# A change to a kernel

A Trainium2 kernel in Tile. Each change is traced through the code before it is run; then its result is given, and at the end why.

## The reference

~~~python
import numpy as np
import jax
import jax.numpy as jnp
def _softmax(x, axis=-1):
    return jax.nn.softmax(x, axis=axis)
def _gelu(x):
    return jax.nn.gelu(x, approximate=True)
def _silu(x):
    return jax.nn.silu(x)
def _sigmoid(x):
    return jax.nn.sigmoid(x)
def _layernorm(x, axis=-1, eps=1e-5):
    m = jnp.mean(x, axis=axis, keepdims=True)
    v = jnp.var(x, axis=axis, keepdims=True)
    return (x - m) / jnp.sqrt(v + eps)
def _scatter_add(tgt, idx, src, axis=0):
    return tgt.at[idx].add(src)
def _segment_sum(src, seg, n):
    return jax.ops.segment_sum(src, seg, n)
kernel_name = 'mk_adj_seq_d2_adj_512_3ed22e'
def setup_inputs(seed: int = 0):
    np.random.seed(seed)
    _w = jnp.asarray
    def _rec_inputs():
        import jax
        import jax.numpy as jnp
        _gk = jax.random.key(seed)
        x = 7.22e-05 + 1 * jax.random.normal(jax.random.fold_in(_gk, 1), (64, 256, 512), jnp.float32)
        _a = jax.random.bernoulli(jax.random.fold_in(_gk, 2), 0.03125, (64, 256, 256))
        _a = jnp.logical_or(_a, jnp.swapaxes(_a, -1, -2))
        _a = jnp.logical_or(_a, jnp.eye(256, dtype=bool))
        _af = _a.astype(jnp.float32)
        adj = _af
        return x, adj
    x, adj = _rec_inputs()
    def _L0_gnn_setup():
        import jax, jax.numpy as jnp
        import numpy as np
        BS, N, H = (8, 2048, 512)
        NEG_INF = -1000000000.0
        LEAKY_SLOPE = 0.01
        key = jax.random.key(seed)
        ks = jax.random.split(key, 8)
        feats = jax.random.normal(ks[0], (BS, N, H), dtype=jnp.float32)
        adj = jax.random.randint(ks[1], (BS, N, N), 0, 2).astype(jnp.float32)
        adj = jnp.maximum(adj, jnp.eye(N, dtype=jnp.float32)[None])
        s = 1.0 / np.sqrt(H)
        return {'feats': feats, 'adj_mat': adj, 'fc_w': jax.random.normal(ks[2], (H, H), dtype=jnp.float32) * s, 'fc_b': jax.random.normal(ks[3], (H,), dtype=jnp.float32) * s, 'q_w': jax.random.normal(ks[4], (1, H), dtype=jnp.float32) * s, 'q_b': jax.random.normal(ks[5], (1,), dtype=jnp.float32) * s, 'k_w': jax.random.normal(ks[6], (1, H), dtype=jnp.float32) * s, 'k_b': jax.random.normal(ks[7], (1,), dtype=jnp.float32) * s}
    _L0_gnn_all = _L0_gnn_setup()
    _L0_gnn_in = {k: v for k, v in _L0_gnn_all.items() if k in ('fc_w', 'fc_b', 'q_w', 'q_b', 'k_w', 'k_b', )}
    del _L0_gnn_all
    def _L1_gnn_setup():
        import jax, jax.numpy as jnp
        import numpy as np
        NUM_HEADS = 8
        EPS = 1e-09
        key = jax.random.key(seed)
        ks = jax.random.split(key, 8)
        B, N, D = (2, 2048, 512)
        s = 1.0 / np.sqrt(D)
        x = jax.random.normal(ks[0], (B, N, D), dtype=jnp.float32)
        adjacency = jax.random.uniform(ks[1], (B, N, N), dtype=jnp.float32)
        W_q = jax.random.normal(ks[2], (D, D), dtype=jnp.float32) * s
        W_k = jax.random.normal(ks[3], (D, D), dtype=jnp.float32) * s
        W_v = jax.random.normal(ks[4], (D, D), dtype=jnp.float32) * s
        b_q = jnp.zeros((D,), jnp.float32)
        b_k = jnp.zeros((D,), jnp.float32)
        b_v = jnp.zeros((D,), jnp.float32)
        w_g = jax.random.normal(ks[5], (2 * D,), dtype=jnp.float32) * (1.0 / np.sqrt(2 * D))
        b_g = jnp.zeros((), jnp.float32)
        return {'x': x, 'adjacency': adjacency, 'W_q': W_q, 'b_q': b_q, 'W_k': W_k, 'b_k': b_k, 'W_v': W_v, 'b_v': b_v, 'w_g': w_g, 'b_g': b_g}
    _L1_gnn_all = _L1_gnn_setup()
    _L1_gnn_in = {k: v for k, v in _L1_gnn_all.items() if k in ('W_q', 'b_q', 'W_k', 'b_k', 'W_v', 'b_v', 'w_g', 'b_g', )}
    del _L1_gnn_all
    return {
        "x": x,
        "adj": adj,
        "L0_gnn_fc_w": _L0_gnn_in["fc_w"],
        "L0_gnn_fc_b": _L0_gnn_in["fc_b"],
        "L0_gnn_q_w": _L0_gnn_in["q_w"],
        "L0_gnn_q_b": _L0_gnn_in["q_b"],
        "L0_gnn_k_w": _L0_gnn_in["k_w"],
        "L0_gnn_k_b": _L0_gnn_in["k_b"],
        "L1_gnn_W_q": _L1_gnn_in["W_q"],
        "L1_gnn_b_q": _L1_gnn_in["b_q"],
        "L1_gnn_W_k": _L1_gnn_in["W_k"],
        "L1_gnn_b_k": _L1_gnn_in["b_k"],
        "L1_gnn_W_v": _L1_gnn_in["W_v"],
        "L1_gnn_b_v": _L1_gnn_in["b_v"],
        "L1_gnn_w_g": _L1_gnn_in["w_g"],
        "L1_gnn_b_g": _L1_gnn_in["b_g"],
    }
def reference(x, adj, L0_gnn_fc_w, L0_gnn_fc_b, L0_gnn_q_w, L0_gnn_q_b, L0_gnn_k_w, L0_gnn_k_b, L1_gnn_W_q, L1_gnn_b_q, L1_gnn_W_k, L1_gnn_b_k, L1_gnn_W_v, L1_gnn_b_v, L1_gnn_w_g, L1_gnn_b_g):
    import jax
    import jax.numpy as jnp
    def _L0_gnn_ref(feats, adj_mat, fc_w, fc_b, q_w, q_b, k_w, k_b):
        import jax, jax.numpy as jnp
        import numpy as np
        BS, N, H = (8, 2048, 512)
        NEG_INF = -1000000000.0
        LEAKY_SLOPE = 0.01
        feat_proj = jnp.einsum('bnh,oh->bno', feats, fc_w) + fc_b
        q = jnp.einsum('bnh,oh->bno', feat_proj, q_w) + q_b
        k = jnp.einsum('bnh,oh->bno', feat_proj, k_w) + k_b
        logits = q + jnp.swapaxes(k, 2, 1)
        masked = logits + (1.0 - adj_mat) * NEG_INF
        masked = jnp.where(masked >= 0, masked, LEAKY_SLOPE * masked)
        atten = jax.nn.softmax(masked, axis=-1)
        out = jnp.einsum('bnm,bmh->bnh', atten, feat_proj)
        return out + feats
    def _L1_gnn_ref(x, adjacency, W_q, b_q, W_k, b_k, W_v, b_v, w_g, b_g):
        import jax, jax.numpy as jnp
        import numpy as np
        NUM_HEADS = 8
        EPS = 1e-09
        B, N, D = x.shape
        H = NUM_HEADS
        hd = D // H
        Q = (x @ W_q + b_q).reshape(B, N, H, hd)
        K = (x @ W_k + b_k).reshape(B, N, H, hd)
        V = (x @ W_v + b_v).reshape(B, N, H, hd)
        scores = jnp.einsum('bihd,bjhd->bhij', Q, K) / jnp.sqrt(jnp.float32(hd))
        a = x @ w_g[:D]
        c = x @ w_g[D:]
        soul_bias = a[:, :, None] + c[:, None, :] + b_g
        scores = scores + (soul_bias + jnp.log(adjacency + EPS))[:, None, :, :]
        attn = jax.nn.softmax(scores, axis=-1)
        out = jnp.einsum('bhij,bjhd->bihd', attn, V).reshape(B, N, D)
        return out + x
    x = _L0_gnn_ref(x, adj, L0_gnn_fc_w, L0_gnn_fc_b, L0_gnn_q_w, L0_gnn_q_b, L0_gnn_k_w, L0_gnn_k_b)
    x = _L1_gnn_ref(x, adj, L1_gnn_W_q, L1_gnn_b_q, L1_gnn_W_k, L1_gnn_b_k, L1_gnn_W_v, L1_gnn_b_v, L1_gnn_w_g, L1_gnn_b_g)
    return x
~~~

## The kernel

This version passes the check below. Parts that the changes do not touch are left out, as marked.

~~~python
from contextlib import ExitStack
import concourse.bass as bass
import concourse.tile as tile
from concourse import act_sets
from concourse import mybir
from concourse.bass import ts
from concourse.masks import make_identity
from concourse._compat import with_exitstack
F32 = mybir.dt.float32
I32 = mybir.dt.int32
AF = mybir.ActivationFunctionType
ALU = mybir.AluOpType
AX = mybir.AxisListType
ENGINES = {getattr(mybir.EngineType, e) for e in ("PE", "DVE", "Activation", "Pool", "SP")}
P = 128
# ... lines 16 to 38 left out
):
    nc = tc.nc
    NB, N, D = x.shape
    NH = 8
    HD = D // NH
    B = 32
    RS = P // 4
    NC = D // P
    TPG = N // P
    GP = 2
    T = GP * TPG
    TOK = GP * N
    NG = NB // GP
    SCALE = 1.0 / HD**0.5
    HALF = D // 2
# ... lines 54 to 56 left out
    const = ctx.enter_context(tc.tile_pool(name="const", bufs=1))
    both = [i for i, a in enumerate(act_sets.SETS) if a.name == "natural_log_exp_and_others"]
# ... lines 59 to 69 left out
    def column(src, tag, pool=const, q=nc.sync):
# ... lines 71 to 73 left out
    def row(src, tag, pool=const):
# ... lines 75 to 85 left out
            pt = psum.tile([P, 512], F32, tag="bank", name=f"pfc_{hc}")
# ... lines 87 to 94 left out
    recip0 = const.tile([P, NG, T], F32, tag="recip0", name="recip0")
    recip1 = const.tile([P, NR, GP, NC, N // B], F32, tag="recip1", name="recip1")
    def fast():
        main = ExitStack()
        with main:
            one = main.enter_context(tc.tile_pool(name="one", bufs=1))
            wts = main.enter_context(tc.tile_pool(name="wts", bufs=1))
            two = main.enter_context(tc.tile_pool(name="two", bufs=2))
            four = main.enter_context(tc.tile_pool(name="four", bufs=4))
            eight = main.enter_context(tc.tile_pool(name="eight", bufs=8))
            ps = main.enter_context(
                tc.tile_pool(name="ps", bufs=8, space=bass.MemoryType.PSUM)
            )
            def bank(name):
                return ps.tile([P, 512], F32, tag="bank", name=name)
            dram = main.enter_context(
                tc.tile_pool(name="dram", bufs=2, space=bass.MemoryType.DRAM)
            )
            drams = main.enter_context(
                tc.tile_pool(name="drams", bufs=4, space=bass.MemoryType.DRAM)
            )
            def load_adj(g):
                a_sb = one.tile([P, TPG, GP * N // B, B], F32, tag="adj", name=f"adj_{g}")
                src = af[ts(g, TOK), :].rearrange(
# ... lines 119 to 123 left out
            def load_x(g):
# ... lines 125 to 136 left out
            fc_nat = one.tile([P, T, D], F32, tag="xT", name="fc_nat")
# ... lines 138 to 181 left out
            def constant():
                both = two.tile([P, NC], F32, tag="c", name="qk_col")
# ... lines 184 to 187 left out
                pk = bank("pk")
# ... lines 189 to 195 left out
            def constants_of_projections():
                pc = bank("pc")[:, 0:HALF]
                for c in range(NC):
                    for n, (w, o) in enumerate(((wq_sb, 0), (wq_sb, 1), (wv_sb, 0), (wv_sb, 1))):
                        nc.tensor.matmul(
# ... lines 201 to 203 left out
                            skip_group_check=True,
                        )
                rows = two.tile([P, HALF], F32, tag="xt", name="pc_rows")
                nc.scalar.copy(rows, pc)
                def add():
                    pt = bank("pct")
                    for m in range(2):
                        nc.tensor.transpose(pt[:, ts(m, P)], rows[:, ts(m, P)], ident)
                    cols = pt[:, 0 : 2 * P].rearrange("p (m n r) -> p n m r", m=2, r=RS)
                    for n, col in enumerate((bq_col, bq_col, bv_col, bv_col)):
                        half = col[:, ts(n % 2, 2)]
                        nc.vector.tensor_tensor(half, half, cols[:, n, :, 0], ALU.add)
                    nc.vector.tensor_tensor(bv_col, bv_col, fcb_col, ALU.add)
# ... lines 217 to 229 left out
            def blocks_of_tokens(xT, name):
                b11, b12, b21, b22 = (block(xT, f, k) for f, k in ((0, 0), (0, 1), (1, 0), (1, 1)))
                s = one.tile([P, 4, 2, N], F32, tag="tb", name=name)
                sums = ((b12, b11), (b22, s[:, 0]), (b22, b12), (b21, s[:, 1]))
                def issue(n):
                    nc.vector.tensor_tensor(s[:, n], *sums[n], ALU.subtract)
                return {1: b11, 2: b21, 3: b22, 4: s[:, 3], 5: s[:, 0], 6: s[:, 1], 7: s[:, 2]}, issue
            def blocks_of_x1(xp, name):
# ... lines 238 to 244 left out
                s = one.tile([P, 4, TPG * HALF], F32, tag="tb", name=name)
# ... lines 246 to 248 left out
                xc = one.tile([P, 3, TPG * HALF], F32, tag="xT", name=f"{name}_c")
                def issue(n):
                    nc.vector.tensor_tensor(t[n], *sums[n], ALU.subtract)
                def copy(n):
                    nc.scalar.copy(place(xc[:, n]), (given[0], given[2], given[3])[n])
# ... lines 254 to 259 left out
                return blocks, copies, issue, copy
            class Product:
                def __init__(self, name, a, b, out, rows, bias=None):
                    self.name, self.a, self.b, self.out = name, a, b, out
                    self.rows, self.bias = rows, bias
                def add(self, n, dst, start):
                    a, b = a_w[self.a][n], self.b[n]
                    l, r = (b, a) if self.rows else (a, b)
                    for m in range(2):
                        for k in range(2):
                            o, lk, rk = dst[:, m], l[:, k], r[:, k]
                            if len(rk.shape) == 3:
                                o = o.rearrange("p (t n) -> p t n", t=TPG)
                            elif len(rk.shape) == 4:
                                o = o.rearrange("p (t a m) -> p t a m", t=TPG, m=B)
                            nc.tensor.matmul(
                                o, lhsT=lk[:, ts(m, P)] if len(lk.shape) == 2 else lk[:, m], rhs=rk,
                                start=(start and m == 0 and k == 0), stop=(m == 1 and k == 1),
                                skip_group_check=True,
                            )
                def fresh(self, n):
                    dst = bank(f"{self.name}_{n}").rearrange("p (m k) -> p m k", m=2)
                    self.add(n, dst, True)
                    return dst
                def read(self, dst, src, o):
                    if self.bias is None:
                        nc.scalar.copy(dst, src)
                        return
                    for m in range(2):
                        nc.scalar.activation(
                            dst[:, m], src[:, m], AF.Identity,
                            bias=self.bias[:, 2 * o + m : 2 * o + m + 1],
                        )
                def keep(self, src, o, n):
                    s = four.tile([P, 2, HALF], F32, tag="s", name=f"{self.name}_s{n}")
                    self.read(s, src, o)
                    return s
                def sum(self, o, k, src, s):
                    nc.vector.tensor_tensor(self.out(o, k), src, s, ALU.add)
                def p1(self):
                    self.r = self.fresh(1)
                def keep_1(self):
                    self.s1 = self.keep(self.r, 0, 1)
                def p2(self):
                    self.r1 = self.fresh(2)
                def sum_00(self):
                    self.sum(0, 0, self.r1, self.s1)
                def p6(self):
                    self.add(6, self.r, False)
                    self.s2 = self.keep(self.r, 1, 2)
                def p7(self):
                    self.r2 = self.fresh(7)
                def p5(self):
                    self.add(5, self.r, False)
                    self.s4 = self.keep(self.r, 1, 4)
                def sum_11(self):
                    self.sum(1, 1, self.r2, self.s4)
                def p3(self):
                    self.add(3, self.r, False)
                    self.read(self.out(0, 1), self.r, 0)
                def p4(self):
                    self.add(4, self.r2, False)
                def sum_10(self):
                    self.sum(1, 0, self.r2, self.s2)
            class Mixed(Product):
                def __init__(self, name, a, b, out, r):
                    super().__init__(name, a, b, out, True)
                    self.recip = r
                def keep(self, src, o, n):
                    k = n // 4
                    s = four.tile([P, 2, HALF], F32, tag="s", name=f"{self.name}_s{n}")
                    for m in range(2):
                        nc.scalar.mul(s[:, m], src[:, m], self.recip[:, TPG * k + m : TPG * k + m + 1])
                    nc.gpsimd.tensor_tensor(s, s, self.out(o, k), ALU.add)
                    return s
                def sum(self, o, k, src, s):
                    dst = self.out(o, k)
                    for m in range(2):
                        nc.vector.scalar_tensor_tensor(
                            dst[:, m], src[:, m], self.recip[:, TPG * k + m : TPG * k + m + 1],
                            s[:, m], ALU.mult, ALU.add,
                        )
                def p3(self):
                    self.r3 = self.fresh(3)
                def add_01(self):
# ... lines 345 to 350 stand in the diff
                    out=junk, in0=src, in1=w_row, scale=1.0, scalar=init,
                    op0=ALU.mult, op1=ALU.add, accum_out=dst,
                )
            v_all = one.tile([P, T, D], F32, tag="v", name="v")
            q_cols = const.tile([P, B], F32, tag="q_cols", name="q_cols")
            nc.gpsimd.memset(q_cols, 0.0)
            ALL = 2 * NC * N // B + TOK // B
            class Group:
                older = None
                def __init__(self, g):
                    self.g = g
                    self.k = two.tile([P, T], F32, tag="k", name=f"k_{g}")
                    self.q = q_cols
                def load_adj(self):
                    self.a = load_adj(self.g)
                def load_x(self):
                    self.x = load_x(self.g)
                def dot_k(self, t):
                    dot_rows(
                        self.x[:, t, :], wk_row, kqc if self.g == 0 else 0.0,
                        self.k[:, t : t + 1], f"jk_{self.g}_{t}",
                    )
                def dot_q(self, t):
                    dot_rows(
                        self.x[:, t, :], wq_row, 0.0, self.q[:, t : t + 1], f"jq_{self.g}_{t}"
                    )
                def adjt(self, mask=False):
                    g = self.g
                    self.am = two.tile([P, TPG, GP, N], F32, tag="am", name=f"am_{g}")
                    self.e0 = one.tile([P, TPG, GP, N], F32, tag="e0", name=f"e0_{g}")
                    flat = "p j g i -> p (j g i)"
                    am, e0 = self.am.rearrange(flat), self.e0.rearrange(flat)
                    nc.vector.transpose(am, self.a.rearrange("p j b c -> p (j b c)"))
                    if mask:
                        nc.vector.tensor_scalar(e0, am, 1.0, 1e9, ALU.subtract, ALU.mult)
                def mask(self):
                    flat = "p j g i -> p (j g i)"
                    am, e0 = self.am.rearrange(flat), self.e0.rearrange(flat)
                    nc.scalar.activation(e0, am, AF.Identity, bias=minus)
                    nc.scalar.activation(e0, e0, AF.Identity, bias=kqc, scale=1e9)
                def add_eps(self):
                    am = self.am.rearrange("p j g i -> p (j g i)")
                    nc.scalar.activation(am, am, AF.Identity, bias=eps)
                def queries(self):
                    pt = bank(f"qrow_{self.g}")
# ... lines 396 to 400 left out
                    self.qrow = one.tile([P, TOK], F32, tag="qrow", name=f"qrow_{self.g}")
                    nc.scalar.copy(self.qrow, pt)
                def turn_q(self):
                    self.qt = two.tile([P, B], F32, tag="qt", name=f"qt_{self.g}")
                    nc.vector.transpose(self.qt, self.q)
                def spread(self):
                    q = dram.tile([B, P // B, B], F32, tag="q", name=f"q_{self.g}")
                    nc.sync.dma_start(q.rearrange("t a r -> a t r"), self.qt)
                    self.qrow = one.tile([P, TOK], F32, tag="qrow", name=f"qrow_{self.g}")
                    nc.sync.dma_start(
                        self.qrow,
                        q[0:T].rearrange("t a r -> (t a r)").unsqueeze(0).to_broadcast([P, TOK]),
                    )
                def weights(self, jc):
                    for gr in range(GP):
                        self.logits(jc, gr)
                    self.leaky(jc)
                def logits(self, jc, gr):
                    t = gr * TPG + jc
                    eg = self.e0[:, jc, gr]
                    nc.vector.scalar_tensor_tensor(
                        eg, self.qrow[:, ts(gr, N)], self.k[:, t : t + 1], eg, ALU.add, ALU.add
                    )
                def leaky(self, jc):
# ... lines 425 to 434 stand in the diff
                        self.parts_all = two.tile(
                            [P, ALL], F32, tag="part", name=f"part0_{self.g}"
                        )
                    else:
                        self.parts_all = self.older.part_all
                    nc.vector.transpose(self.es0t, self.es0)
                def part_0(self):
                    nc.vector.tensor_reduce(
                        self.parts_all[:, ALL - TOK // B : ALL],
                        self.es0t.rearrange("p (m c) -> p m c", c=B), AX.X, ALU.add,
                    )
                def recip(self):
                    lo = ALL - TOK // B
                    first = lo if self.older is None else 0
                    all_sums = bank(f"rc_{self.g}")[:, 0:ALL]
                    nc.tensor.matmul(
                        all_sums[:, first:ALL], lhsT=every, rhs=self.parts_all[:, first:ALL],
                        start=True, stop=True,
                    )
# ... lines 454 to 456 left out
                    tot = one.tile([P, T], F32, tag="tot0", name=f"tot0_{self.g}")
                    for q in range(P // B):
                        rows = slice(q * B, (q + 1) * B)
                        nc.scalar.copy(
                            tot[rows, :], pt[rows, :].rearrange("p (t q) -> p q t", q=P // B)[:, q]
                        )
                    nc.vector.reciprocal(recip0[:, self.g, :], tot)
                def sums(self):
                    sm = bank(f"sm0_{self.g}")[:, 0:P]
                    for jc in range(TPG):
                        for t in range(T):
                            gr, ic = divmod(t, TPG)
                            nc.tensor.matmul(
                                sm[ts(t, RS), :], lhsT=ones[:, 0, :], rhs=self.e0[:, jc, gr, ts(ic, P)],
                                start=(jc == 0), stop=(jc == TPG - 1), tile_position=(0, t * RS),
                            )
                    self.sms = one.tile([P, P], F32, tag="oTs", name=f"sms_{self.g}")
                    nc.scalar.copy(self.sms, sm)
                def recip_of_sums(self):
                    pt = bank(f"rc_{self.g}")[:, 0:P]
                    nc.tensor.transpose(pt, self.sms, ident)
# ... lines 478 to 505 stand in the diff
                    fp = v_all
                    for t in range(T):
                        pt = bank(f"xTp_{g}_{t}")
                        for c in range(NC):
                            nc.tensor.transpose(pt[:, ts(c, P)], self.x[:, t, ts(c, P)], ident)
                        nc.vector.tensor_copy(
                            xT[:, :, ts(t, P)], pt.rearrange("p (c n) -> p c n", c=NC)
                        )
                        if t == 0:
                            spread_rows(rows_qk)
                    fcT = transposed_weights(fc_nat, wts, ps, nc.scalar.copy)
                    for t in range(T):
                        self.dot_q(t)
                    def product(t):
                        pp = bank(f"fp_{g}_{t}")
                        for c in range(NC):
                            nc.tensor.matmul(
                                pp, lhsT=xT[:, c, ts(t, P)], rhs=fcT[:, c, :],
                                start=(c == 0), stop=(c == NC - 1),
                            )
                        nc.scalar.copy(fp[:, t, :], pp)
# ... lines 527 to 529 left out
                    for t in range(T):
                        self.dot_k(t)
                    self.adjt(True)
# ... lines 533 to 535 left out
                    self.add_eps()
# ... lines 537 to 546 left out
                    self.begin()
                    sums = blocks_of_weights(wv_sb, "v") + blocks_of_weights(fcT, "fc")
                    for t in range(T):
                        gr, ic = divmod(t, TPG)
                        po = bank(f"x1p_{g}_{t}")
                        for j in range(TPG):
                            nc.tensor.matmul(
                                po, lhsT=self.e0[:, j, gr, ts(ic, P)], rhs=fp[:, gr * TPG + j, :],
# ... lines 555 to 558 left out
                        nc.vector.scalar_tensor_tensor(
                            self.x[:, t, :], po, recip0[:, g, t : t + 1], self.x[:, t, :],
                            ALU.mult, ALU.add,
# ... lines 562 to 565 left out
                def begin(self):
                    g = self.g
                    def to(dst):
                        return lambda o, k: block(dst, o, k)
                    def to_v(o, k):
                        return self.v[:, TPG * k : TPG * (k + 1), o * HALF : (o + 1) * HALF]
                    self.d = {}
                    self.e, self.esum, self.oTs, self.sms1, self.osb = {}, {}, {}, {}, {}
                    self.x1T = one.tile([P, 2, GP, TPG * HALF], F32, tag="x1T", name=f"x1T_{g}")
                    self.c = two.tile([P, T], F32, tag="c", name=f"c_{g}")
                    self.qT = one.tile([P, NC, TOK], F32, tag="qT", name=f"qT_{g}")
                    self.kT = one.tile([P, NC, TOK], F32, tag="kT", name=f"kT_{g}")
                    self.v = v_all
                    b, c, self.xsum, self.copy = blocks_of_x1(self.x1T, f"t1b_{g}")
                    self.pv = Product(f"pv_{g}", "v", c, to_v, True)
                    self.pq = Product(f"pq_{g}", "q", b, to(self.qT), False, bq_col)
                    self.pk = Product(f"pk_{g}", "k", b, to(self.kT), False)
                def turn_x(self, o, k):
                    x1 = self.x[:, TPG * k : TPG * (k + 1), o * HALF : (o + 1) * HALF]
                    xt = two.tile([P, TPG * HALF], F32, tag="xt", name=f"xt_{self.g}_{o}{k}")
                    nc.vector.transpose(
                        xt.rearrange("p (q n m) -> p n q m", q=P // B, m=B), x1
                    )
                    self.xt = xt
                def put(self, o, k):
                    d = drams.tile([P, TPG * HALF], F32, tag="x1", name=f"xd_{self.g}_{o}{k}")
                    nc.sync.dma_start(d, self.xt)
                    self.d[o, k] = d
                def fetch(self, o, k):
                    src = self.d[o, k].rearrange("(a r) (q n) -> q r a n", r=B, q=P // B)
                    dst = self.x1T[:, o, k].rearrange("(q r) (a n) -> q r a n", r=B, a=P // B)
# ... lines 597 to 610 left out
                def keys(self, t):
# ... lines 612 to 614 left out
                def residual(self, gr):
# ... lines 616 to 626 left out
                def turn_residual(self, gr):
# ... lines 628 to 632 left out
                def scores(self, u):
# ... lines 634 to 656 left out
                def factor(self, u, jc):
# ... lines 658 to 662 left out
                def both(self, u):
                    self.esum[u] = one.tile([P, 2, 2, N], F32, tag="es", name=f"es_{self.g}_{u}")
                    nc.vector.tensor_tensor(self.esum[u], self.e[u, 0], self.e[u, 1], ALU.add)
                def attend(self, gr):
                    g = self.g
                    tag = "adj" if g == NG - 1 and gr == 0 else "oTs"
                    self.oTs[gr] = one.tile([P, 2, 512], F32, tag=tag, name=f"oTs_{g}_{gr}")
# ... lines 670 to 684 left out
                def est(self, u):
# ... lines 686 to 692 left out
                def part_of(self, u):
# ... lines 694 to 697 left out
                def totals_0(self):
                    half = NC * N // B // 2
# ... lines 700 to 706 left out
                def ratios_0(self):
# ... lines 708 to 716 left out
                def ratios(self, gr):
# ... lines 718 to 724 left out
                def sums_of_e(self, gr):
                    g = self.g
                    sm = bank(f"sm_{g}_{gr}")[:, 0:N]
                    for hg in range(2):
                        for jc in range(TPG):
                            for n in range(4):
                                nc.tensor.matmul(
# ... lines 732 to 734 left out
                                    tile_position=(0, n * RS), skip_group_check=True,
                                )
                    self.sms1[gr] = two.tile([P, N], F32, tag="xt", name=f"sms1_{g}_{gr}")
                    nc.scalar.copy(self.sms1[gr], sm)
                def turn(self, gr):
                    g = self.g
                    self.osb[gr] = one.tile([P, NC * N], F32, tag="osb", name=f"osb_{g}_{gr}")
                    nc.vector.transpose(self.osb[gr], self.oTs[gr].rearrange("p a i -> p (a i)"))
                def ratios_r(self, gr):
                    g, nb = self.g, N // B
                    rc = two.tile([P, 2, nb], F32, tag="rc", name=f"rc_{g}_{gr}")
# ... lines 746 to 754 left out
                def divide(self, gr):
# ... lines 756 to 763 left out
                def complete(self, gr):
                    nc.vector.tensor_tensor(self.xb[gr], self.osb[gr], self.xb[gr], ALU.add)
                    self.osb[gr] = self.xb[gr]
                def ratios_t(self, gr):
                    self.st = one.tile([P, N], F32, tag="es", name=f"st_{self.g}_{gr}")
                    nc.vector.transpose(self.st, self.sms1[gr])
                def finish(self, gr, hg):
                    g, nb = self.g, N // B
                    if hg == 0:
                        self.osb[gr] = one.tile(
                            [P, NC * N], F32, tag=("e0", "osb")[gr], name=f"osb_{g}_{gr}"
# ... lines 775 to 778 left out
                    nc.vector.transpose(o, self.oTs[gr][:, hg, :])
# ... lines 780 to 782 left out
                    nc.vector.tensor_tensor(o, o, self.xb[gr][:, ts(hg, 512)], ALU.add)
                    if hg == 1:
                        self.store(gr, gr == 0)
                def store(self, gr, last=False):
                    queues = 2 * (nc.sync, nc.scalar) if last else 4 * (nc.sync,)
                    dst = of[ts(self.g * GP + gr, N), :].rearrange(
                        "(b r) (n q c) -> q r n b c", r=B, q=P // B, c=B
                    )
                    src = self.osb[gr].rearrange("p (n b c) -> p n b c", n=NC, c=B)
                    for q in range(P // B):
                        queues[q].dma_start(dst[q], src[q * B : (q + 1) * B])
            def in_range(lo, hi, name):
                n0, n1 = (hi - lo) * T, (hi - lo) * GP * NC * N // B
                ok = one.tile([P, n0 + n1], F32, tag="junk", name=f"ok_{name}")
                for src, a, b in ((recip0[:, lo:hi].rearrange("p g t -> p (g t)"), 0, n0),
                                  (recip1[:, (lo + 1) % NR : (lo + 1) % NR + hi - lo].rearrange(
                                      "p g a h b -> p (g a h b)"), n0, n0 + n1)):
                    nc.vector.tensor_scalar(ok[:, a:b], src, R_LOW, None, ALU.is_ge)
                    nc.vector.scalar_tensor_tensor(
                        ok[:, a:b], src, R_HIGH, ok[:, a:b], ALU.is_le, ALU.mult
                    )
                okp = const.tile([P, 1], F32, tag=f"okp_{name}", name=f"okp_{name}")
                nc.vector.tensor_reduce(okp, ok, AX.X, ALU.min)
                if "all" in checked:
                    nc.vector.tensor_tensor(okp, okp, checked["all"], ALU.min)
                checked["all"] = okp
            FIRST = """
                F.features_first
                F.pq.p1 F.pq.keep_1 F.copy:0 F.pk.p1 F.pk.keep_1 F.pv.p1 F.pv.keep_1 F.keys:2 F.keys:3
                F.xsum:0 F.keys:0 F.xsum:1 F.keys:1 X.load_x X.load_adj F.xsum:2 F.pq.p6
                F.pq.p7 F.pq.p2 F.pq.sum_00 F.xsum:3 X.dot_q:0 X.dot_q:1
                F.pq.p5 F.pk.p6 F.pq.sum_11 F.pq.p3 X.dot_q:2 X.dot_q:3 X.turn_q X.spread
                F.pq.p4 F.pq.sum_10 F.copy:1 F.copy:2 X.adjt X.dot_k:0 X.dot_k:1
                F.pk.p7 F.pk.p5 F.pk.sum_11 F.residual:0 X.dot_k:2 F.pk.p2 F.pk.sum_00 X.dot_k:3
                F.turn_residual:0 F.pk.p3 F.pk.p4 F.pk.sum_10 X.mask X.add_eps
                F.pv.p6 F.pv.p7 X.logits:0:0 X.logits:0:1 X.logits:1:0 X.leaky:0 X.logits:1:1
# ... lines 819 to 845 stand in the diff
                A.part_of:3 F.pv.p6 F.scores:2 F.scores:3 F.scores:0 F.scores:1 F.pv.p7
                A.totals:1 F.pv.p5 F.pv.p3 F.residual:1 F.factor:2:0 F.factor:2:1
                F.factor:3:0 F.factor:3:1 F.factor:0:0 F.factor:0:1 F.factor:1:0 F.pv.sum_11
                A.ratios:1 F.factor:1:1 A.divide:1 A.complete:1 A.store:1 F.turn_residual:1
                F.sums_of_e:1 F.sums_of_e:0 F.attend:1 F.ratios_t:1 F.ratios_r:1
                F.ratios_t:0 F.ratios_r:0 F.pv.p2 check_ranges F.pv.sum_00 F.pv.p4
                turn_checked F.finish:1:0 F.pv.sum_10 F.finish:1:1 F.attend:0 flag_ready
                F.finish:0:0 F.finish:0:1
            """
            def check_ranges():
                in_range(NG - NCHECK, NG, "last")
            def turn_checked():
                checked["row"] = bank("pok")[0:1, 0:P]
                nc.tensor.transpose(checked["row"], checked["all"], ident)
            def flag_ready():
                oks = one.tile([1, 2], F32, tag="oks", name="oks")
                nc.vector.tensor_reduce(oks[:, 0:1], checked["row"], AX.X, ALU.min)
                nc.vector.tensor_copy(flag, oks[:, 0:1])
            checked = {}
            def step(d, a, f, n, own):
                f.older = d
                groups = {"D": d, "A": a, "F": f, "X": n}
                pieces = (FIRST if a is None else STEP).split()
                if n is None:
                    pieces = pieces[: pieces.index("F.pk.p4") + 1] + LAST.split()
# ... lines 871 to 882 left out
            with tc.manual_schedule(engines=ENGINES):
                f = Group(0)
                f.x, f.a = x_0, adj_0
                warm = bank("warm")
# ... lines 887 to 892 left out
                for g in range(NG):
                    n = Group(g + 1) if g + 1 < NG else None
                    def check():
                        if d is not None and d.g % NCHECK == 1:
                            in_range(max(d.g + 1 - NCHECK, 0), d.g + 1, f"{d.g}")
                    own = {
                        "check": check, "check_ranges": check_ranges, "turn_checked": turn_checked,
# ... lines 900 to 903 left out
    def general(pool):
        w = dict(
            fcb_row=row(fc_b, "fcb_row", pool), bv_row=row(b_v, "bv_row", pool),
            wga_row=row(w_g[0:D], "wga_row", pool), wgc_row=row(w_g[D : 2 * D], "gwgc_row", pool),
# ... lines 908 to 914 left out
        with tc.tile_pool(name="gwps", bufs=2, space=bass.MemoryType.PSUM) as wps:
            fcT = transposed_weights(fc_nat, pool, wps, nc.vector.tensor_copy)
        with tc.For_i(0, NG, 1) as g, ExitStack() as stack:
            one = stack.enter_context(tc.tile_pool(name="gone", bufs=1))
            ps = stack.enter_context(
                tc.tile_pool(name="gps", bufs=4, space=bass.MemoryType.PSUM)
            )
            def bank(name):
                return ps.tile([P, 512], F32, tag="gbank", name=name)
            def tile_of(shape, name):
                return one.tile([P, *shape], F32, tag=name, name=name)
            tok = bass.ds(g * TOK, TOK)
            x_sb = tile_of([T, D], "gx")
# ... lines 928 to 930 left out
            def transposed(src, name):
                dst = tile_of([NC, TOK], name)
                for c in range(NC):
                    pt = bank(f"{name}p{c}")
                    for t in range(T):
                        nc.tensor.transpose(pt[:, ts(t, P)], src[:, t, ts(c, P)], ident)
                    nc.vector.tensor_copy(dst[:, c, :], pt)
                return dst
            def product(dst, lhsT, rhs):
                for c in range(NC):
                    nc.tensor.matmul(
                        dst, lhsT=lhsT(c), rhs=rhs(c), start=(c == 0), stop=(c == NC - 1)
                    )
            def dots(src, w_row, init, name):
                dst = tile_of([T], name)
# ... lines 946 to 952 left out
            def as_row(col, name):
# ... lines 954 to 958 left out
                dst = tile_of([TOK], name)
# ... lines 960 to 965 left out
            xT = transposed(x_sb, "gxT")
# ... lines 967 to 970 left out
            e0 = tile_of([T, N], "ge0")
# ... lines 972 to 974 left out
            for t in range(T):
                pf = bank(f"gpf{t}")
# ... lines 977 to 1031 left out
            for t in range(T):
                j0 = (t // TPG) * TPG
                for h in range(NH):
# ... lines 1035 to 1042 left out
                    s1 = tile_of([1], "gs1")
# ... lines 1044 to 1065 left out
    with tc.If(fine == 0):
        with tc.tile_pool(name="gw", bufs=1) as pool:
# ... lines 1068 to 1097 left out
~~~

## The check

Each version is built for the chip and then run in the instruction-level simulator with its race detector on. The run must end, and the outputs must be finite and agree with the reference within bounds. A version can fail by a data race, a semaphore race, a deadlock, NaN or inf, wrong values, a read of memory that it has not written, or a refusal by the build. The simulator fills memory that was never written with NaN and refuses most reads of bytes that still belong to an earlier tile. Tile gives a tile its slot at its first write; tiles of one tag take their slots in the order in which the code first writes them, while other ready work may be reordered; a deadlock over slots is found when the kernel is built.

## Change 1, to the kernel above

~~~diff
--- before.py
+++ after.py
@@ -345,6 +345,51 @@
                     self.sum(0, 1, self.r, self.out(0, 1))
                 def sum_01(self):
                     self.sum(0, 1, self.r3, self.out(0, 1))
+            class Mix:
+                def __init__(self, name, a, b, out):
+                    self.name, self.a, self.b, self.out = name, a, b, out
+                def add(self, n, dst, start):
+                    for g in range(GP):
+                        for m in range(2):
+                            nc.tensor.matmul(
+                                dst[:, g, m], lhsT=self.a[n][:, g, ts(m, P)], rhs=self.b[n][:, g],
+                                start=(start and g == 0 and m == 0), stop=(g == GP - 1 and m == 1),
+                                skip_group_check=True,
+                            )
+                def fresh(self, n):
+                    dst = bank(f"{self.name}_{n}").rearrange("p (g m k) -> p g m k", g=GP, m=2)
+                    self.add(n, dst, True)
+                    return dst
+                def keep(self, src, n):
+                    s = four.tile([P, GP, 2, N // 2], F32, tag="s", name=f"{self.name}_s{n}")
+                    nc.scalar.copy(s, src)
+                    return s
+                def sum(self, o, k, src, s):
+                    nc.vector.tensor_tensor(self.out(o, k), src, s, ALU.add)
+                def p1(self):
+                    self.r = self.fresh(1)
+                    self.s1 = self.keep(self.r, 1)
+                def p7(self):
+                    self.r2 = self.fresh(7)
+                    self.s7 = self.keep(self.r2, 7)
+                def p6(self):
+                    self.add(6, self.r, False)
+                    self.s2 = self.keep(self.r, 2)
+                def p2(self):
+                    self.r1 = self.fresh(2)
+                def sum_00(self):
+                    self.sum(0, 0, self.r1, self.s1)
+                def p5(self):
+                    self.add(5, self.r, False)
+                def sum_11(self):
+                    self.sum(1, 1, self.r, self.s7)
+                def p4(self):
+                    self.add(4, self.r2, False)
+                def sum_10(self):
+                    self.sum(1, 0, self.r2, self.s2)
+                def p3(self):
+                    self.add(3, self.r, False)
+                    nc.scalar.copy(self.out(0, 1), self.r)
             def dot_rows(src, w_row, init, dst, name):
                 junk = one.tile([P, D], F32, tag="junk", name=name)
                 nc.vector.tensor_tensor_reduce(
@@ -425,10 +470,6 @@
                     e = self.e0[:, jc].rearrange("p g i -> p (g i)")
                     nc.vector.scalar_tensor_tensor(e, e, 0.01, e, ALU.mult, ALU.max)
                     nc.scalar.activation(e, e, AF.Exp)
-                def add_tiles(self):
-                    self.es0 = two.tile([P, TOK], F32, tag="xt", name=f"es0_{self.g}")
-                    e0, es0 = self.e0, self.es0.rearrange("p (g i) -> p g i", g=GP)
-                    nc.vector.tensor_tensor(es0, e0[:, 0], e0[:, 1], ALU.add)
                 def turn_0(self):
                     self.es0t = two.tile([P, TOK], F32, tag="xt", name=f"es0t_{self.g}")
                     if self.older is None:
@@ -478,28 +519,54 @@
                     nc.vector.reciprocal(
                         recip0[:, self.g, :], pt.rearrange("p (t r) -> p t r", t=T)[:, :, 0]
                     )
-                def mix(self, c):
+                def begin_mix(self):
+                    g, half = self.g, N // 2
+                    self.yT = one.tile([P, NC, TOK], F32, tag="xT", name=f"yT_{g}")
+                    self.xs = one.tile([P, 4, GP, HALF], F32, tag="tb", name=f"xs_{g}")
+                    self.et = one.tile([P, 3, GP, half], F32, tag="oTs", name=f"et_{g}")
+                    self.es0 = two.tile([P, TOK], F32, tag="xt", name=f"es0_{g}")
+                    x = self.x.rearrange("p (g j) (f d) -> p f j g d", j=TPG, f=2)
+                    self.xb11, self.xb12, self.xb21, self.xb22 = (
+                        x[:, f, j] for f, j in ((0, 0), (0, 1), (1, 0), (1, 1))
+                    )
+                    self.eb11, self.eb12, self.eb21, self.eb22 = (
+                        self.e0[:, j, :, ts(i, half)] for j, i in ((0, 0), (0, 1), (1, 0), (1, 1))
+                    )
+                    es0 = self.es0.rearrange("p (g i n) -> p i g n", g=GP, n=half)
+                    xs, et = self.xs, self.et
+                    self.sums_x = (
+                        (xs[:, 0], self.xb21, self.xb22, ALU.subtract),
+                        (xs[:, 1], self.xb11, xs[:, 0], ALU.subtract),
+                        (xs[:, 2], self.xb21, self.xb11, ALU.subtract),
+                        (xs[:, 3], self.xb12, xs[:, 1], ALU.subtract),
+                    )
+                    self.sums_e = (
+                        (et[:, 0], self.eb12, self.eb11, ALU.subtract),
+                        (et[:, 1], self.eb22, et[:, 0], ALU.add),
+                        (et[:, 2], self.eb21, et[:, 1], ALU.subtract),
+                        (es0[:, 0], self.eb11, self.eb21, ALU.add),
+                        (es0[:, 1], self.eb12, self.eb22, ALU.add),
+                    )
+                    a = {1: self.xb11, 2: self.xb12, 3: xs[:, 3], 4: self.xb22, 5: xs[:, 0],
+                         6: xs[:, 1], 7: xs[:, 2]}
+                    b = {1: self.eb11, 2: self.eb21, 3: self.eb22, 4: et[:, 2], 5: et[:, 0],
+                         6: et[:, 1], 7: es0[:, 1]}
+                    yT = self.yT.rearrange("p (f m) (g k n) -> p f k g m n", f=2, g=GP, n=half)
+                    self.y = Mix(f"y_{g}", a, b, lambda o, k: yT[:, o, k])
+                def sum_x(self, n):
+                    dst, l, r, op = self.sums_x[n]
+                    nc.gpsimd.tensor_tensor(dst, l, r, op)
+                def sum_e(self, n):
+                    dst, l, r, op = self.sums_e[n]
+                    nc.vector.tensor_tensor(dst, l, r, op)
+                def begin_features(self):
                     g = self.g
-                    if c == 0:
-                        def of_tokens(src):
-                            return lambda o, k: src[
-                                :, TPG * k : TPG * (k + 1), o * HALF : (o + 1) * HALF
-                            ]
-                        self.yT = one.tile([P, NC, TOK], F32, tag="xT", name=f"yT_{g}")
-                        b, self.ysum = blocks_of_tokens(self.yT, f"tb_{g}")
-                        self.pf = Mixed(
-                            f"pf_{g}", "fc", b, of_tokens(self.x), recip0[:, g, :]
-                        )
-                    y = bank(f"y_{g}_{c}")
-                    for gr in range(GP):
-                        for j in range(TPG):
-                            nc.tensor.matmul(
-                                y[:, ts(gr, N)], lhsT=self.x[:, gr * TPG + j, ts(c, P)],
-                                rhs=self.e0[:, j, gr, :],
-                                start=(gr == 0 and j == 0), stop=(gr == GP - 1 and j == TPG - 1),
-                                skip_group_check=True,
-                            )
-                    nc.scalar.copy(self.yT[:, c, :], y)
+                    def of_tokens(src):
+                        return lambda o, k: src[
+                            :, TPG * k : TPG * (k + 1), o * HALF : (o + 1) * HALF
+                        ]
+                    b, self.ysum = blocks_of_tokens(self.yT, f"tb_{g}")
+                    self.pf = Mixed(f"pf_{g}", "fc", b, of_tokens(self.x), recip0[:, g, :])
                 def features_first(self):
                     g = self.g
                     xT = one.tile([P, NC, TOK], F32, tag="qT", name=f"xT_{g}")
@@ -819,27 +886,7 @@
                 F.pv.p5 F.pv.p2 F.pv.sum_11 X.leaky:1 F.pv.p3 F.pv.p4 F.pv.sum_00 F.pv.sum_10
             """
             STEP = """
-                F.begin F.add_tiles F.turn_0 A.scores:0 A.factor:0:0 A.factor:0:1 F.part_0
-                A.both:0 A.scores:1 A.factor:1:1 A.scores:2 A.scores:3 F.mix:0 A.factor:1:0
-                A.factor:2:0 F.mix:1 A.factor:2:1 A.factor:3:1 F.recip F.ysum:0 F.mix:2
-                F.mix:3 A.factor:3:0 D.ratios:1 F.ysum:1 D.divide:1 A.est:0 F.pf.p1 F.ysum:2
-                A.both:1 F.pf.p2 F.pf.keep_1 F.pf.sum_00 F.turn_x:0:0 F.ysum:3 F.put:0:0
-                F.pf.p6 F.pf.p7 A.part_of:0 A.residual:1 F.pf.p5 F.pf.add_01 F.pf.p3
-                F.fetch:0:0 F.pf.sum_01 F.pf.sum_11 F.turn_x:1:1 F.put:1:1 F.turn_x:0:1
-                A.attend:0 A.est:1 D.complete:1 A.part_of:1 A.turn:0 F.put:0:1 A.attend:1
-                F.copy:0 F.fetch:0:1 A.totals_0 A.ratios_0 F.pf.p4 F.fetch:1:1 F.pf.sum_10
-                F.pq.p1 F.turn_x:1:0 F.put:1:0 F.fetch:1:0 A.both:2 F.xsum:0 F.pq.keep_1
-                F.keys:2 F.pk.p1 F.pk.keep_1 F.xsum:1 F.xsum:2 F.keys:3 A.est:2 D.store:1
-                F.keys:0 A.divide:0 F.pv.p1 F.keys:1 F.pv.keep_1 F.pq.p6 F.pq.p7 F.pq.p2
-                A.complete:0 X.load_x F.pq.sum_00 A.part_of:2 F.pq.p5 F.pq.sum_11 F.pk.p6
-                F.copy:2 F.xsum:3 A.turn_residual:1 F.pq.p3 F.pq.p4 A.both:3 X.load_adj
-                X.dot_q:0 X.dot_q:1 F.pq.sum_10 X.dot_q:2 F.copy:1 X.dot_q:3 X.turn_q
-                A.turn:1 X.dot_k:0 F.pk.p7 F.pk.p5 F.pk.sum_11 X.dot_k:1 X.adjt F.pk.p2
-                X.mask F.pk.p3 F.pk.p4 X.spread X.dot_k:2 X.dot_k:3 check F.pv.p6 A.est:3
-                F.pk.sum_00 F.pv.p7 X.logits:1:1 F.pv.p5 F.residual:0 F.pv.p2 F.pk.sum_10
-                A.part_of:3 X.add_eps X.logits:0:0 X.logits:0:1 F.pv.sum_11 F.pv.p3
-                X.leaky:0 X.logits:1:0 X.leaky:1 F.pv.sum_00 A.store:0 F.turn_residual:0
-                F.pv.p4 F.pv.sum_10
+                F.begin_mix F.sum_x:0 F.sum_e:3 F.sum_e:4 F.sum_e:0 F.turn_0 F.sum_x:1 F.sum_e:1 F.part_0 F.sum_x:2 F.sum_e:2 F.sum_x:3 A.scores:0 A.factor:0:0 A.factor:0:1 A.both:0 A.scores:1 A.factor:1:1 A.scores:2 A.scores:3 F.y.p1 F.y.p7 F.y.p6 F.y.p2 F.y.sum_00 F.y.p5 F.y.sum_11 F.y.p4 F.y.sum_10 F.recip D.ratios:1 D.divide:1 F.y.p3 F.begin_features F.pf.p2 F.pf.p1 F.pf.keep_1 F.ysum:2 F.ysum:0 F.ysum:1 F.pf.p7 F.pf.sum_00 F.begin F.turn_x:0:0 F.put:0:0 F.pf.p6 F.ysum:3 F.pf.p3 F.pf.add_01 F.pf.p5 F.pf.sum_11 F.turn_x:1:1 F.fetch:0:0 F.put:1:1 F.pf.sum_01 F.turn_x:0:1 A.factor:1:0 A.factor:2:0 A.factor:2:1 A.factor:3:1 A.factor:3:0 A.est:0 A.both:1 A.part_of:0 A.residual:1 A.attend:0 A.est:1 D.complete:1 A.part_of:1 A.turn:0 F.put:0:1 A.attend:1 F.copy:0 F.fetch:0:1 A.totals_0 A.ratios_0 F.pf.p4 F.fetch:1:1 F.pf.sum_10 F.pq.p1 F.turn_x:1:0 F.put:1:0 F.fetch:1:0 A.both:2 F.xsum:0 F.pq.keep_1 F.keys:2 F.pk.p1 F.pk.keep_1 F.xsum:1 F.xsum:2 F.keys:3 A.est:2 D.store:1 F.keys:0 A.divide:0 F.pv.p1 F.keys:1 F.pv.keep_1 F.pq.p6 F.pq.p7 F.pq.p2 A.complete:0 X.load_x F.pq.sum_00 A.part_of:2 F.pq.p5 F.pq.sum_11 F.pk.p6 F.copy:2 F.xsum:3 A.turn_residual:1 F.pq.p3 F.pq.p4 A.both:3 X.load_adj X.dot_q:0 X.dot_q:1 F.pq.sum_10 X.dot_q:2 F.copy:1 X.dot_q:3 X.turn_q A.turn:1 X.dot_k:0 F.pk.p7 F.pk.p5 F.pk.sum_11 X.dot_k:1 X.adjt F.pk.p2 X.mask F.pk.p3 F.pk.p4 X.spread X.dot_k:2 X.dot_k:3 check F.pv.p6 A.est:3 F.pk.sum_00 F.pv.p7 X.logits:1:1 F.pv.p5 F.residual:0 F.pv.p2 F.pk.sum_10 A.part_of:3 X.add_eps X.logits:0:0 X.logits:0:1 F.pv.sum_11 F.pv.p3 X.leaky:0 X.logits:1:0 X.leaky:1 F.pv.sum_00 A.store:0 F.turn_residual:0 F.pv.p4 F.pv.sum_10
             """
             LAST = """
                 F.pk.sum_00 F.pk.sum_10 F.residual:0 A.store:0 F.turn_residual:0 A.est:3
~~~

### Trace

1. Hunks.
 - Hunk 1 adds `class Mix`: one PSUM bank per `fresh`, viewed as `p (g m k)`, tag "s" tiles, and accumulation into `self.r` and `self.r2`.
 - Hunk 2 removes `add_tiles` (tag "xt").
 - Hunk 3 replaces `mix` by `begin_mix` (yT on "xT", xs on "tb", et on "oTs", es0 on "xt"), `sum_x` on GpSimd, `sum_e` on VectorE, and `begin_features`.
 - Hunk 4 rewrites the first part of `STEP`: `F.begin` moves later, five `A.factor` pieces move later, and the `F.pf` pieces are reordered.

2. Shapes. N=256, half=128, HALF=256, GP=2. `self.a[n][:, g, ts(m, P)]` is [128,128], `self.b[n][:, g]` is [128,128], and `dst[:, g, m]` is [128,128]. A bank is 2·2·128 = 512 fp32, which is 2 KiB, one bank. `yT[:, o, k]` is [P, g, m, n] = [P,2,2,128], matching `src` and `s`. Each `tensor_tensor` of `Mix.sum` has one PSUM input. GpSimd's `sum_x` reads and writes only x and xs, both in SBUF.

3. PSUM flags in `Mix.add`. The first trip (g=0, m=0) has start true and clears the bank's bits; (0,1), (1,0), (1,1) write disjoint columns without start, so their clear bits make them overwrite. The Trainium skill's PSUM page gives exactly this rule. `add(6, self.r, False)` then adds to all four pieces. The partial sums are sound.

4. Is the algebra of `Mix` right? With x0 = A21−A22, x1 = A11−A21+A22, x2 = A21−A11, x3 = A12−x1, and t0 = B12−B11, t1 = B22+t0, t2 = B21−t1, b[7] = B12+B22:
 - P1+P6 = A11B22 + A11B12 − A21B22 − A21B12 + A21B11 + A22B22 + A22B12 − A22B11.
 - Adding P5 leaves A11B22 + A11B12 − A21B22 + A22B22. Adding P7 gives A21B12 + A22B22, the block (1,1).
 - P1+P6+P5+P3 = A11B12 + A12B22, the block (0,1).
 - P1+P6+P7+P4 = A21B11 + A22B21, the block (1,0).
 The calls p1, p7, p6, p2, sum_00, p5, sum_11, p4, sum_10, p3 follow that: s7 is kept before p4, s2 before p5. The new y is correct.

5. Are operands written before use? `sum_x:0..3` and `sum_e:3,4,0,1,2` all precede `F.y.p1`. `turn_0` needs both es0 halves; `sum_e:3` and `sum_e:4` come before it, and their layout `(g i n)` equals the removed `(g i)`. `F.recip` precedes `F.pf.keep_1`, which reads recip0.

6. Slots. "tb": xs was last read by `F.y.p3`; `ysum:2` writes the next tile later. "oTs": et is last read by `F.y.p4`, before `A.attend:0`. et is 3·2·128·4 = 3 KiB against oTs at 4 KiB, and xs and yT are 8 KiB like their tag partners. "xt": es0 and es0t fill two slots; `turn_x` follows their readers. No cycle appears in the printed lines.

7. PSUM banks. The body of `scores` is left out, so the banks it takes are not counted here. y takes r, r2, r1 = 3 at `F.y.p2`, and pf again 3 at `F.pf.p7` and `F.pf.p3` after `sum_00` frees r1. These would fit eight slots, but the total rests on unseen lines.

8. `F.begin` moves after `F.pf.sum_00`. It creates tiles and objects; `turn_x:0:0` and `put:0:0`, which need x and `self.d`, come after it. Its tb and xT tiles first get written by `xsum` and `copy`, later still. Nothing breaks here.

9. The reordered `pf`. `ysum:1` follows `ysum:0`, `ysum:3` follows `ysum:1`; p7 reads s[:,2], p6 reads s[:,1], and the late `F.pf.p4` reads s[:,3]. Each read has its writer in front. `p2` before `p1` is harmless because r1 is its own bank.

10. What does `add_01` need? Its body is `self.sum(0, 1, self.r, self.out(0, 1))`: recip·r plus x into block (0,1). `sum_01` then adds r3, which is P3. The base class states the wanted value: `p5` does `self.add(5, self.r, False)`, then `p3` does `self.add(3, self.r, False)` and reads it to `out(0, 1)`. So block (0,1) is P1+P6+P5+P3, and `add_01` has to read r after p5.

11. The order before was `F.pf.p5 F.pf.add_01 F.pf.p3`. The new one is `F.pf.p6 F.ysum:3 F.pf.p3 F.pf.add_01 F.pf.p5 F.pf.sum_11`. At `add_01`, r holds P1+P6. Could another line put P5 into block (0,1)? After it, `p5` adds P5 to r and `keep(self.r, 1, 4)` carries it only to s4 for `sum_11`, block (1,1). `sum_01` reads r3, a fresh bank with only P3. None supplies it. Tile would order p5's matmuls after the VectorE read of r, so this is no race: the code's order itself is wrong.

12. Size. P5 is a "fc" block combination times `b12 - b11` of yT (a[5] with s[:,0]), scaled by recip0. That is the difference of two blocks of attention mixtures through weights of scale 1/√512: tenths against an x of about unit size. It is finite, lands in x1 for half the features of half the tokens of every group after the first, and x1 is also the last residual, so it reaches the output directly, besides the scores and values.

13. Weighing: `Mix`, its tags and operands close on printed lines. The early `add_01` is certain on every schedule; a slot deadlock is only possible and rests on unseen lines. The forecast is finite, wrong values from the missing P5 in block (0,1).

Verdict before the run: it gives wrong values (chance of passing: 4 in 100).

### Result

The version produced NaN or inf.

~~~text
NonfiniteError: dt.float32@sc_1_2_0_1_1184_set:[[512, 128], [1, 512]]_acted has 1 nonfinite elements, 0.00152587890625%
~~~

## Trying a fix

Steps 10 and 11 found it: `F.pf.add_01` reads r before `F.pf.p5`. The message's single nonfinite element, of 128·512, is in `sc_1_2_0_1`, likely a group 1 score exponential. Step 12 missed that without P5 the other half's unnormalized terms, scaled by `recip0`, stay uncancelled.

~~~diff
--- before.py
+++ after.py
@@ -887,5 +887,5 @@
             """
             STEP = """
-                F.begin_mix F.sum_x:0 F.sum_e:3 F.sum_e:4 F.sum_e:0 F.turn_0 F.sum_x:1 F.sum_e:1 F.part_0 F.sum_x:2 F.sum_e:2 F.sum_x:3 A.scores:0 A.factor:0:0 A.factor:0:1 A.both:0 A.scores:1 A.factor:1:1 A.scores:2 A.scores:3 F.y.p1 F.y.p7 F.y.p6 F.y.p2 F.y.sum_00 F.y.p5 F.y.sum_11 F.y.p4 F.y.sum_10 F.recip D.ratios:1 D.divide:1 F.y.p3 F.begin_features F.pf.p2 F.pf.p1 F.pf.keep_1 F.ysum:2 F.ysum:0 F.ysum:1 F.pf.p7 F.pf.sum_00 F.begin F.turn_x:0:0 F.put:0:0 F.pf.p6 F.ysum:3 F.pf.p3 F.pf.add_01 F.pf.p5 F.pf.sum_11 F.turn_x:1:1 F.fetch:0:0 F.put:1:1 F.pf.sum_01 F.turn_x:0:1 A.factor:1:0 A.factor:2:0 A.factor:2:1 A.factor:3:1 A.factor:3:0 A.est:0 A.both:1 A.part_of:0 A.residual:1 A.attend:0 A.est:1 D.complete:1 A.part_of:1 A.turn:0 F.put:0:1 A.attend:1 F.copy:0 F.fetch:0:1 A.totals_0 A.ratios_0 F.pf.p4 F.fetch:1:1 F.pf.sum_10 F.pq.p1 F.turn_x:1:0 F.put:1:0 F.fetch:1:0 A.both:2 F.xsum:0 F.pq.keep_1 F.keys:2 F.pk.p1 F.pk.keep_1 F.xsum:1 F.xsum:2 F.keys:3 A.est:2 D.store:1 F.keys:0 A.divide:0 F.pv.p1 F.keys:1 F.pv.keep_1 F.pq.p6 F.pq.p7 F.pq.p2 A.complete:0 X.load_x F.pq.sum_00 A.part_of:2 F.pq.p5 F.pq.sum_11 F.pk.p6 F.copy:2 F.xsum:3 A.turn_residual:1 F.pq.p3 F.pq.p4 A.both:3 X.load_adj X.dot_q:0 X.dot_q:1 F.pq.sum_10 X.dot_q:2 F.copy:1 X.dot_q:3 X.turn_q A.turn:1 X.dot_k:0 F.pk.p7 F.pk.p5 F.pk.sum_11 X.dot_k:1 X.adjt F.pk.p2 X.mask F.pk.p3 F.pk.p4 X.spread X.dot_k:2 X.dot_k:3 check F.pv.p6 A.est:3 F.pk.sum_00 F.pv.p7 X.logits:1:1 F.pv.p5 F.residual:0 F.pv.p2 F.pk.sum_10 A.part_of:3 X.add_eps X.logits:0:0 X.logits:0:1 F.pv.sum_11 F.pv.p3 X.leaky:0 X.logits:1:0 X.leaky:1 F.pv.sum_00 A.store:0 F.turn_residual:0 F.pv.p4 F.pv.sum_10
+                F.begin_mix F.sum_x:0 F.sum_e:3 F.sum_e:4 F.sum_e:0 F.turn_0 F.sum_x:1 F.sum_e:1 F.part_0 F.sum_x:2 F.sum_e:2 F.sum_x:3 A.scores:0 A.factor:0:0 A.factor:0:1 A.both:0 A.scores:1 A.factor:1:1 A.scores:2 A.scores:3 F.y.p1 F.y.p7 F.y.p6 F.y.p2 F.y.sum_00 F.y.p5 F.y.sum_11 F.y.p4 F.y.sum_10 F.recip D.ratios:1 D.divide:1 F.y.p3 F.begin_features F.pf.p2 F.pf.p1 F.pf.keep_1 F.ysum:2 F.ysum:0 F.ysum:1 F.pf.p7 F.pf.sum_00 F.begin F.turn_x:0:0 F.put:0:0 F.pf.p6 F.ysum:3 F.pf.p3 F.pf.p5 F.pf.add_01 F.pf.sum_11 F.turn_x:1:1 F.fetch:0:0 F.put:1:1 F.pf.sum_01 F.turn_x:0:1 A.factor:1:0 A.factor:2:0 A.factor:2:1 A.factor:3:1 A.factor:3:0 A.est:0 A.both:1 A.part_of:0 A.residual:1 A.attend:0 A.est:1 D.complete:1 A.part_of:1 A.turn:0 F.put:0:1 A.attend:1 F.copy:0 F.fetch:0:1 A.totals_0 A.ratios_0 F.pf.p4 F.fetch:1:1 F.pf.sum_10 F.pq.p1 F.turn_x:1:0 F.put:1:0 F.fetch:1:0 A.both:2 F.xsum:0 F.pq.keep_1 F.keys:2 F.pk.p1 F.pk.keep_1 F.xsum:1 F.xsum:2 F.keys:3 A.est:2 D.store:1 F.keys:0 A.divide:0 F.pv.p1 F.keys:1 F.pv.keep_1 F.pq.p6 F.pq.p7 F.pq.p2 A.complete:0 X.load_x F.pq.sum_00 A.part_of:2 F.pq.p5 F.pq.sum_11 F.pk.p6 F.copy:2 F.xsum:3 A.turn_residual:1 F.pq.p3 F.pq.p4 A.both:3 X.load_adj X.dot_q:0 X.dot_q:1 F.pq.sum_10 X.dot_q:2 F.copy:1 X.dot_q:3 X.turn_q A.turn:1 X.dot_k:0 F.pk.p7 F.pk.p5 F.pk.sum_11 X.dot_k:1 X.adjt F.pk.p2 X.mask F.pk.p3 F.pk.p4 X.spread X.dot_k:2 X.dot_k:3 check F.pv.p6 A.est:3 F.pk.sum_00 F.pv.p7 X.logits:1:1 F.pv.p5 F.residual:0 F.pv.p2 F.pk.sum_10 A.part_of:3 X.add_eps X.logits:0:0 X.logits:0:1 F.pv.sum_11 F.pv.p3 X.leaky:0 X.logits:1:0 X.leaky:1 F.pv.sum_00 A.store:0 F.turn_residual:0 F.pv.p4 F.pv.sum_10
             """
             LAST = """
~~~

With `F.pf.p5` directly before `F.pf.add_01`, r holds P1+P6+P5 when it is read, and `sum_01` adds P3, which completes block (0,1). The swap allocates no tile between the two pieces, so the counts of PSUM banks and of "s" tiles stay as they were in a version that was built. The remaining risk is a later fault in left-out lines or the rounding of the new products; both look small. Chance of passing: 90 in 100.

The patched version passed the check.

The pass confirms that reading r after `F.pf.p5` is enough; the patched version was not run on a chip. The swap cures the fault. It gives up only the early place of `add_01`; all of `Mix` stays. That an exponential overflowed in group 1's scores is a guess at the left-out body of `scores`, and no run shows x1's size.

## Why change 1 failed

The deciding rule is the code's own: `p5` does `self.add(5, self.r, False)`, so `add_01`, which reads the same accumulator, gets P5 only if it comes later. Before the change, `F.pf.p5 F.pf.add_01 F.pf.p3` kept that order. Waits for the bank follow the order of the pieces as written and cannot supply a missing product. A chip would compute the same wrong block; whether `general` would then overwrite the output rests on lines left out.

The trace in hindsight. Steps 10 and 11 found the cause; the forecast failed at step 12. It called the missing term "tenths against an x of about unit size" and "finite", as if `recip0` normalised everything in P5. The printed `sum` scales with `self.recip[:, TPG * k + m : TPG * k + m + 1]`, the reciprocal of the output token only, while `b12 - b11` also holds the other graph's unnormalised sums. Those foreign terms cancel among the products; left over, they have no such bound.

The step then said that the error reaches "the scores and values" without asking what an exponential does with it. The second layer's exponential is left out, but the first layer's, in `leaky`, is `nc.scalar.activation(e, e, AF.Exp)` with no maximum subtracted, and `in_range` tests reciprocals against `R_LOW` and `R_HIGH`; both pointed to overflow as a live outcome. Step 13 carried "finite" into the forecast unproved.

The algebra of `Mix` in step 4 recounts correctly, and the patched version passed with `Mix` unchanged, so no second fault lay behind the first in this check. Step 6's "like their tag partners" passes over `xc`, which is 3·512·4 = 6 KiB on tag "xT"; this is harmless, since a slot takes the size of its largest tile.

To carry over. When pieces of a Strassen-type schedule are reordered, list which products each accumulator holds at every read. If a product is lost, size the leftover with the scale factors actually applied, and follow it into any exponential before calling the result finite.
